# A change to a kernel

A Trainium2 kernel in raw Bass. Each change is traced through the code before it is run; then its result is given, and at the end why.

## The inputs

The reference program's inputs, by name, type and shape:

~~~text
L0_attn_x: float32 [1, 1024, 256]
L0_attn_Wq: float32 [256, 256]
L0_attn_Wk: float32 [64, 256]
L0_attn_Wv: float32 [64, 256]
L0_attn_Wo: float32 [256, 256]
L0_ffn_w_gate: float32 [256, 8]
L0_ffn_w1: float32 [8, 256, 512]
L0_ffn_w3: float32 [8, 256, 512]
L0_ffn_w2: float32 [8, 512, 256]
L1_attn_in_proj_w: float32 [10272, 256]
L1_attn_conv_w: float32 [6144, 1, 4]
L1_attn_conv_b: float32 [6144]
L1_attn_dt_bias: float32 [32]
L1_attn_A_log: float32 [32]
L1_attn_D: float32 [32]
L1_attn_norm_w: float32 [4096]
L1_attn_out_proj_w: float32 [256, 4096]
L1_ffn_w_gate: float32 [256, 1024]
L1_ffn_w_up: float32 [256, 1024]
L1_ffn_w_down: float32 [1024, 256]
~~~

## The kernel

This version passes the check below. Parts that the changes do not touch are left out, as marked.

~~~python
from contextlib import ExitStack
import concourse.bass as bass
from concourse import mybir
F32 = mybir.dt.float32
F32R = mybir.dt.float32r
BF16 = mybir.dt.bfloat16
U32 = mybir.dt.uint32
I32 = mybir.dt.int32
ALU = mybir.AluOpType
ACT = mybir.ActivationFunctionType
AX_X = mybir.AxisListType.X
P = 128
D = 256
S = 1024
TT = S // P
KD = D // P
BANK = 512
LN_EPS = 1e-5
class Space:
    def __init__(self, nc, ctx, prefix):
        self.nc, self.ctx, self.prefix, self.sems = nc, ctx, prefix, []
    def sb(self, name, shape, dt=F32):
        return self.ctx.enter_context(self.nc.sbuf_tensor(f"{self.prefix}_{name}", shape, dt))
    def ps(self, name, shape, dt=F32):
        return self.ctx.enter_context(self.nc.psum_tensor(f"{self.prefix}_{name}", shape, dt))
    def sem(self, name):
        self.sems.append(self.ctx.enter_context(self.nc.semaphore(f"{self.prefix}_{name}")))
        return self.sems[-1]
# ... lines 29 to 47 left out
        last = nc.vector.bn_stats(stats[:, t, :], x[:, t, :])
    return last
class LayerNorm:
    def __init__(self, sp, stats, banks, keep_f32=True, parts=None):
        self.banks = banks
        self.stats = stats
# ... lines 54 to 56 left out
        self.eps = sp.sb("ln_eps", [P, 1])
# ... lines 58 to 68 left out
    PAIRS = TT // 2
# ... lines 70 to 76 left out
        for half in range(2):
# ... lines 78 to 92 left out
        for half in range(2):
# ... lines 94 to 118 left out
EXPERTS = 8
# ... lines 120 to 128 left out
def moe_layer(nc, xres, stats, ident, route, w_gate, w1, w3, w2, rows, sums, pool_dma, tag):
    with ExitStack() as ctx:
        sp = Space(nc, ctx, tag)
# ... lines 132 to 134 left out
        eps = sp.sb("eps", [P, 1])
# ... lines 136 to 151 left out
        more = sp.sb("more_than", [P, EXPERTS, EXPERTS])
        count = sp.sb("items_of", [P, EXPERTS])
        upto = sp.sb("items_up_to", [P, EXPERTS])
        before = sp.sb("items_before", [P, EXPERTS])
# ... lines 156 to 179 left out
        out_ps = [sp.ps(f"out{b}", [P, BANK]) for b in range(2)]
# ... lines 181 to 234 left out
        def _(dve):
            step = 0
            def then(ins):
                nonlocal step
                step += 1
                ins.then_inc(q["router"], 1)
                dve.wait_ge(q["router"], step)
# ... lines 242 to 329 left out
            def weigh(i):
                b = i % 2
                dve.wait_ge(q["out_done"], i + 1)
                if i == 0:
                    dve.wait_ge(q["slot_w_done"], 1)
                if i >= 2:
                    dve.wait_ge(summed, 16 * (i - 1))
                nc.vector.tensor_scalar(y[b][:], out_ps[b][:, 0:D], slot_w[:, i:i + 1], None, ALU.mult).then_inc(q["y_done"], 1)
# ... lines 338 to 498 left out
def attention_layer(nc, xres, stats, ident, cos_t, sin_t, w_qkv, w_o, tag):
    with ExitStack() as ctx:
        sp = Space(nc, ctx, tag)
# ... lines 502 to 529 left out
        turn_ps = sp.ps("turn", [P, 4, P])
# ... lines 531 to 534 left out
        wh, wl = sp.sem("w_hi_done"), sp.sem("w_lo_done")
# ... lines 536 to 546 left out
        fin = sp.sem("added")
# ... lines 548 to 953 left out
def sparse_ffn_layer(nc, xres, stats, ident, w_gate, w_up, w_down, tag, is_last=False):
    with ExitStack() as ctx:
        sp = Space(nc, ctx, tag)
# ... lines 957 to 959 left out
        eps = sp.sb("eps", [P, 1])
# ... lines 961 to 984 left out
        out_ps = sp.ps("out", [P, D])
        w_parts = (("gate", 0), ("up", 0), ("gate", 1), ("up", 1), ("down", 0))
        loaded = {(n, c): sp.sem(f"{n}{c}_loaded") for n, c in w_parts}
        w_hi_done = sp.sem("w_hi_done")
        w_lo_done = {n: sp.sem(f"w_{n}_lo_done") for n in w_names}
        eps_done, mv_done, std_done, rstd_done = (sp.sem(n) for n in ("eps_done", "mv_done", "std_done", "rstd_done"))
        xn_done, x_turned, x_hi_done, x_lo_done = (sp.sem(n) for n in ("xn_done", "x_turned", "x_hi_done", "x_lo_done"))
        gate_done, up_done, silu_done, h_done = (sp.sem(n) for n in ("gate_done", "up_done", "silu_done", "h_done"))
        mag_done, sparse, steps = sp.sem("mag_done"), sp.sem("sparse"), sp.sem("sparsify_steps")
        h_turned, hT_hi_done, hT_lo_done = (sp.sem(n) for n in ("h_turned", "hT_hi_done", "hT_lo_done"))
        out_done, added = sp.sem("out_done"), sp.sem("added")
# ... lines 996 to 1024 left out
        def _(dve):
# ... lines 1026 to 1071 left out
            def add(t):
# ... lines 1073 to 1106 left out
            else:
# ... lines 1108 to 1110 left out
                dve.wait_ge(added, TT)
                token_stats(nc, stats, xres, (TT - 1,))
        @block.scalar
        def _(act):
            def split(n, c):
                act.wait_ge(loaded[n, c], 16)
                nc.scalar.copy(w_hi[n][:, :, part(n, c)], w_raw[n][:, :, part(n, c)]).then_inc(w_hi_done, 1)
            act.wait_ge(mv_done, TT)
            act.wait_ge(eps_done, 1)
            nc.scalar.activation(std[:], mv[:, :, 1], ACT.Sqrt, bias=eps[:]).then_inc(std_done, 1)
            split("gate", 0)
            split("up", 0)
            def x_high(t, b):
                act.wait_ge(x_turned, t + 1)
                nc.scalar.copy(xT_hi[b][:], xT_ps[:]).then_inc(x_hi_done, 1)
            def turned_high(t):
                for c in range(2):
# ... lines 1128 to 1130 left out
                    nc.scalar.copy(hT_hi[:, 4 * c:4 * c + 4, :], hT_ps[c][:]).then_inc(hT_hi_done, 1)
# ... lines 1132 to 1134 left out
            def body(t, b):
                first, last = static(t) and t == 0, static(t) and t == TT - 1
                for c in range(2):
                    act.wait_ge(gate_done, 2 * t + c + 1)
# ... lines 1139 to 1154 left out
        def _(pe):
            def turn_x(t, b):
# ... lines 1157 to 1161 left out
                last.then_inc(x_turned, 1)
            def ups(t, b, c, between=lambda: None):
# ... lines 1164 to 1167 left out
                for n, bank, done in (("gate", gate_ps[c], gate_done), ("up", up_ps[c], up_done)):
                    if static(t) and t == 0:
                        pe.wait_ge(w_lo_done[n], c + 1)
# ... lines 1171 to 1186 left out
            def down(t):
                pe.wait_ge(hT_lo_done, 2 * t + 2)
                if static(t) and t == 0:
                    pe.wait_ge(w_lo_done["down"], 1)
                else:
                    pe.wait_ge(added, t)
# ... lines 1193 to 1208 left out
HM = 32
PD = 128
NS_ = 128
G = 8
IN = HM * PD
# ... lines 1214 to 1216 left out
NORM_HEADS = IN // G // PD
NC = S // P
NORM_EPS = 1e-6
MASKED = -1e30
def conv_scalar(nc, out, ps, w, bias):
    return nc.scalar.activation(out, ps, ACT.Identity, bias=bias, scale=w(TAPS - 1))
# ... lines 1223 to 1225 left out
def mamba_layer(nc, xres, stats, ident, triangle, mask, in_w, conv_w, conv_b, dt_bias, a_log, d_skip, norm_w, out_w, tag):
    with ExitStack() as ctx:
        sp = Space(nc, ctx, tag)
        keep = dict(
            xhi=sp.sb("xnT_hi", [P, KD, S], F32R), xlo=sp.sb("xnT_lo", [P, KD, S], F32R),
            cT=sp.sb("cT", [P, G, S]),
            b_tok=sp.sb("b_tok", [P, G, NC - 1, NS_]),
# ... lines 1233 to 1248 stand in the diff
        dt, ncum, w_conv, b_conv = keep["dt"], keep["ncum"], keep["w_conv"], keep["b_conv"]
        wdt = sp.sb("w_dt", [P, KD, HM])
        wdt_hi = sp.sb("w_dt_hi", [P, KD, HM], F32R)
        wdt_lo = sp.sb("w_dt_lo", [P, KD, HM], F32R)
        bias = sp.sb("dt_bias", [P, HM])
        alog = sp.sb("a_log", [P, HM])
        a = sp.sb("a", [P, HM])
        tri = sp.sb("triangle", [P, P])
        ones = sp.sb("ones", [P, P])
        z = sp.sb("z", [P, NC, HM])
# ... lines 1259 to 1265 stand in the diff
        pre = [sp.sb(f"conv{n}", [P, S]) for n in range(2)]
        bT = [sp.sb(f"bT{b}", [P, S]) for b in range(2)]
        proj_ps = [sp.ps(f"proj{n}", [P, S]) for n in range(2)]
        turn_ps = [sp.ps(f"turn{n}", [P, 4, P]) for n in range(2)]
        cb_ps = [sp.ps(f"cb{n}", [P, 4, P]) for n in range(2)]
        ln = LayerNorm(sp, stats, [turn_ps_flat(t) for t in turn_ps + cb_ps], keep_f32=False, parts=(keep["xhi"], keep["xlo"]))
        small_in, wdt_in, wdt_split = sp.sem("small_in"), sp.sem("w_dt_in"), sp.sem("w_dt_split")
        w_in = [sp.sem(f"w_in{b}") for b in range(2)]
        w_hi_done, w_lo_done = sp.sem("w_hi_done"), sp.sem("w_lo_done")
# ... lines 1275 to 1280 stand in the diff
        ctx.callback(sp.clear_sems)
        block = ctx.enter_context(nc.Block())
        def edge(g):
            return (isinstance(g, int) and g == 0), (isinstance(g, int) and g == G - 1)
        def is_group(g, k):
# ... lines 1286 to 1294 left out
        def _(sync):
            sync.dma_start(wdt[:], in_w[:, DT0:DT0 + HM].rearrange("(k p) n -> p k n", p=P)).then_inc(wdt_in, 16)
# ... lines 1297 to 1299 left out
            for dst, src in small:
                sync.dma_start(dst, src).then_inc(small_in, 16)
# ... lines 1302 to 1304 left out
                    sync.dma_start(w_raw[b][:, :, n, :], src).then_inc(w_in[b], 16)
            load(0, 0)
            load(1, 1)
            load_head(sync, in_w, keep["w_raw"], 0, head_in)
            with sync.Fori(0, G // 2 - 1) as i:
# ... lines 1310 to 1319 stand in the diff
                pool.wait_ge(w_hi_done, g + 1)
                nc.gpsimd.tensor_tensor(w_lo[b][:], w_raw[b][:], f32(w_hi[b][:]), ALU.subtract).then_inc(w_lo_done, 1)
            with pool.Fori(0, G // 2) as i:
                for b in range(2):
                    low(2 * i + b, b)
            pool.wait_ge(head_split, 1)
            nc.gpsimd.tensor_tensor(keep["w_lo"][0][:], keep["w_raw"][:], f32(keep["w_hi"][0][:]),
                                    ALU.subtract).then_inc(head_split, 1)
        @block.vector
        def _(dve):
# ... lines 1330 to 1332 left out
            def then(ins):
                nonlocal n
                n += 1
                ins.then_inc(step, 1)
                dve.wait_ge(step, n)
            def step_sizes():
# ... lines 1339 to 1344 left out
                then(nc.vector.scalar_tensor_tensor(dt[:], z[:], 0.0, z2[:], ALU.max, ALU.add))
                then(nc.vector.scalar_tensor_tensor(adt[:], dt[:], -1.0, a[:].unsqueeze(1).broadcast_to(heads), ALU.mult, ALU.mult))
            def decays():
                dve.wait_ge(cum_mm, 1)
# ... lines 1349 to 1360 stand in the diff
                tile = HM + G * n + g
                for k in (2, 1, 0):
                    dve.wait_ge(first_tap, 2 * g + n + 1) if k == 2 else dve.wait_ge(tapped, 6 * g + 3 * n + 2 - k)
                    conv_tap(nc, pre[n][:], proj_ps[n][:], w(tile), k).then_inc(tapped, 1)
            def body(g, b):
                taps(g, 0)
                if is_group(g, 1):
                    decays()
                taps(g, 1)
# ... lines 1370 to 1376 stand in the diff
            nc.scalar.copy(wdt_hi[:], wdt[:]).then_inc(wdt_split, 1)
            def high(g, b):
                act.wait_ge(w_in[b], 32 * (g // 2 + 1) if isinstance(g, int) else 16 * (g - b) + 32)
                if not isinstance(g, int) or g >= 2:
                    act.wait_ge(projected, 2 * (g - 1))
                nc.scalar.copy(w_hi[b][:], w_raw[b][:]).then_inc(w_hi_done, 1)
            ln.scalar(nc, before_copies=lambda: high(0, 0))
            act.wait_ge(small_in, 7 * 16)
            def step_sizes():
                act.wait_ge(step, 2)
                nc.scalar.activation(z2[:], z2[:], ACT.Exp).then_inc(act_step, 1)
                act.wait_ge(consts, 1)
                act.wait_ge(act_step, 1)
                nc.scalar.activation(a[:], alog[:], ACT.Exp)
                nc.scalar.activation(z2[:], z2[:], ACT.Ln, bias=ones[:, 0:1]).then_inc(act_step, 1)
            def decays():
                act.wait_ge(step, 6)
                nc.scalar.activation(keep["to_end"][:], z2[:], ACT.Exp)
# ... lines 1395 to 1402 stand in the diff
                if not edge(g)[0]:
                    act.wait_ge(silu_done, 2 * g - 1 + n)
                conv_scalar(nc, pre[n][:].unsqueeze(1), proj_ps[n][:].unsqueeze(1), lambda k: w_conv[:, bass.ds(tile, 1), k],
                            b_conv[:, bass.ds(tile, 1)]).then_inc(first_tap, 1)
            def silu(g, b, n):
                act.wait_ge(tapped, 6 * g + 3 * n + 3)
# ... lines 1409 to 1414 left out
                nc.scalar.activation(out, pre[n][:].unsqueeze(1), ACT.Silu).then_inc(silu_done, 1)
            def copy_b(g):
                for half in range(2):
                    act.wait_ge(b_turned, 2 * g + half + 1)
                    c = 4 - half
                    nc.scalar.copy(b_tok[:, bass.ds(g, 1), 4 * half:4 * half + c, :],
                                   turn_ps[half][:, 0:c, :].unsqueeze(1)).then_inc(b_copied, 1)
            def copy_cb(g):
                for half in range(2):
                    act.wait_ge(cb_mm, 2 * g + half + 1)
                    nc.scalar.copy(cb[:, bass.ds(g, 1), 4 * half:4 * half + 4, :], cb_ps[half][:].unsqueeze(1)).then_inc(cb_copied, 1)
# ... lines 1426 to 1445 left out
            nc.scalar.copy(keep["w_hi"][0][:], keep["w_raw"][:]).then_inc(head_split, 1)
# ... lines 1447 to 1449 left out
        def _(pe):
            ln.tensor(nc, ident)
            def project(g, b, n):
                pe.wait_ge(w_lo_done, g + 1)
                pe.wait_ge(tapped, 6 * g - 3 + 3 * n) if not edge(g)[0] else None
# ... lines 1455 to 1462 left out
            def turn_b(g, b):
                pe.wait_ge(silu_done, 2 * g + 1)
                if is_group(g, 1):
                    pe.wait_ge(cumT_done, 2)
# ... lines 1467 to 1491 left out
            def running_sums():
                pe.wait_ge(consts, 1)
                pe.wait_ge(step, 4)
                flat = cb_ps[1][:].rearrange("p c n -> p (c n)")
                rhs = adt[:].rearrange("p c h -> p (c h)")
# ... lines 1497 to 1507 stand in the diff
                project(g, b, 0)
                if is_group(g, 1):
                    running_sums()
                if not first:
# ... lines 1512 to 1520 left out
            turn_b(G - 1, 1)
            products(G - 1, 1)
def load_head(sync, in_w, w_raw, n, loaded):
    for m, col in enumerate((X0, 0)):
        src = in_w[:, bass.ds(col + n * PD, PD)].rearrange("(k p) n -> p k n", p=P)
# ... lines 1526 to 1544 stand in the diff
        states = sp.sb("states", [P, NC - 1, PD])
        v = sp.sb("v", [P, NORM_HEADS + 2, S])
# ... lines 1547 to 1574 stand in the diff
        PAIRS = TT // 2
        OUT_PAIRS = ((0, None), (1, 2), (3, None), (None, None))
        SUMS = NORM_HEADS - 1
        def is_at(n, k):
            return isinstance(n, int) and n == k
        def after(n, k):
            return not isinstance(n, int) or n >= k
        def v_row(j):
            jn = j % NORM_HEADS
            return jn + 2 if jn >= 2 else 2 * (j // NORM_HEADS) + jn
        def heads(eng, body):
            for n in range(G):
                body(n, n, n // NORM_HEADS)
            with eng.Fori(1, HM // G - 1) as i:
                for j in range(G):
                    body(i * G + j, j, i * (G // NORM_HEADS) + j // NORM_HEADS)
            for n in range(HM - G, HM):
# ... lines 1592 to 1598 stand in the diff
                load_head(sync, in_w, w_raw, n, w_in[b])
            def load_out(gw):
                if after(gw, 1):
                    sync.wait_ge(q["out_mm"], PAIRS * gw)
                src = out_w[bass.ds(gw * NORM_HEADS * PD, NORM_HEADS * PD), :].rearrange("(j p) d -> p j d", p=P)
                sync.dma_start(w_out[:], src).then_inc(w_out_in, 16)
# ... lines 1605 to 1615 stand in the diff
        @block.gpsimd
# ... lines 1617 to 1635 stand in the diff
            def xend_of(n):
                if after(n, 1):
                    pool.wait_ge(q["state_mm"], n)
                for half in range(2):
                    cs = slice(4 * half, min(4 * half + 4, NC - 1))
                    pool.wait_ge(q["xdt_done"], 2 * n + half + 1)
                    nc.gpsimd.tensor_tensor(xend[:, cs, :], xdt[:, cs, :], to_end[:, cs, bass.ds(n, 1)]
                                            .broadcast_to([P, cs.stop - cs.start, PD]), ALU.mult).then_inc(q["xend_done"], 1)
            def sum_squares(n, j, gw):
                jn = j % NORM_HEADS
                if jn:
                    pool.wait_ge(q["squared"], n + 1)
                    pool.wait_ge(q["summed"], SUMS * gw + jn - 1)
                    nc.gpsimd.tensor_tensor(squares[:], squares[:], gs[j % 2][:], ALU.add).then_inc(q["summed"], 1)
            def scale_out(gw):
                pool.wait_ge(w_out_in, 16 * (gw + 1))
                nc.gpsimd.tensor_tensor(w_out[:], w_out[:], norm_w[:, bass.ds(gw * NORM_HEADS, NORM_HEADS)]
                                        .unsqueeze(2).broadcast_to([P, NORM_HEADS, D]), ALU.mult).then_inc(q["w_out_scaled"], 1)
# ... lines 1654 to 1670 stand in the diff
        def _(dve):
            def w(n):
                return lambda k: w_conv[:, bass.ds(n, 1), k]
            def tap(n, j, k):
                if k == 2:
                    dve.wait_ge(q["first_tap"], n + 1)
                else:
                    dve.wait_ge(q["tapped"], 3 * n + 2 - k)
                conv_tap(nc, xs[j % 2][:], proj_ps[:], w(n), k).then_inc(q["tapped"], 1)
            def scale_x(n):
                for half in range(2):
                    dve.wait_ge(q["x_turned"], 2 * n + half + 1)
                    if after(n, 1):
                        dve.wait_ge(q["state_mm"], n)
                        dve.wait_ge(q["xend_done"], 2 * n)
                    nc.vector.tensor_tensor(xdt[:, 4 * half:4 * half + 4, :], turn_ps[half][:],
                                            dt[:, 4 * half:4 * half + 4, bass.ds(n, 1)].broadcast_to([P, 4, PD]),
                                            ALU.mult).then_inc(q["xdt_done"], 1)
            def weigh(n, g, half):
                cs = slice(4 * half, 4 * half + 4)
                dve.wait_ge(q["decay_done"], 2 * n + half + 1)
                nc.vector.tensor_tensor(decay[:, cs, :], decay[:, cs, :], cb[:, g, cs, :], ALU.mult).then_inc(q["weighed"], 1)
            def scan_state(n, c):
                new = turn_ps[c // 4][:, c % 4, :]
                if c == 0:
                    dve.wait_ge(q["state_mm"], n + 1)
                    if after(n, 1):
                        dve.wait_ge(q["y_mm"], n)
                    nc.vector.tensor_copy(states[:, 0, :], new).then_inc(q["state_done"], 1)
                else:
                    dve.wait_ge(q["state_done"], (NC - 1) * n + c)
# ... lines 1702 to 1712 stand in the diff
                    dve.wait_ge(q["out_mm"], PAIRS * gw)
                nc.vector.tensor_tensor(v[:, v_row(j), :], xs[b][:], gs[b][:], ALU.mult).then_inc(q["v_done"], 1)
            def copy_sums(gw):
                dve.wait_ge(q["norm_mm"], gw + 1)
                if after(gw, 1):
                    dve.wait_ge(q["std_done"], gw)
                nc.vector.tensor_copy(sums[:], turn_ps[1][:, 3, 0:TT]).then_inc(q["sums_done"], 1)
            def norm(gw):
# ... lines 1721 to 1729 stand in the diff
                    last = nc.vector.scalar_tensor_tensor(xres[:, t, :], out[:, m, :], rnorm[:, t:t + 1],
                                                          xres[:, t, :], ALU.mult, ALU.add)
                last.then_inc(q["added"], 1)
            def body(n, j, gw):
# ... lines 1734 to 1756 stand in the diff
            for k in (2, 1, 0):
                tap(0, 0, k)
            scale_x(0)
            for half in range(2):
                weigh(0, 0, half)
# ... lines 1762 to 1764 left out
            for p in range(PAIRS):
                add_out(G - 1, p, tail_ps[p])
                dve.wait_ge(q["added"], PAIRS * (G - 1) + p + 1)
                token_stats(nc, stats, xres, (2 * p, 2 * p + 1))
        @block.scalar
        def _(act):
            def high(n, b):
                act.wait_ge(w_in[b], 32 * ((n + 1) // 2) if isinstance(n, int) else 16 * (n + b))
                if after(n, 2):
                    act.wait_ge(q["gate_projected"], n - 1)
                nc.scalar.copy(w_hi[b][:], w_raw[:]).then_inc(q["w_hi_done"], 1)
            def tap(n, j):
                act.wait_ge(q["x_projected"], n + 1)
                if after(n, 2):
                    act.wait_ge(q["v_done"], n - 1)
                conv_scalar(nc, xs[j % 2][:].unsqueeze(1), proj_ps[:].unsqueeze(1), lambda k: w_conv[:, bass.ds(n, 1), k],
                            b_conv[:, bass.ds(n, 1)]).then_inc(q["first_tap"], 1)
            def x_of(n, j):
                act.wait_ge(q["tapped"], 3 * n + 3)
                nc.scalar.activation(xs[j % 2][:], xs[j % 2][:], ACT.Silu).then_inc(q["x_done"], 1)
            def gate_of(n, j, gw):
                act.wait_ge(q["gate_projected"], n + 1)
                jn2 = (j - 2) % NORM_HEADS
                if after(n, 2):
                    if jn2 == 0:
                        act.wait_ge(q["v_done"], n - 1)
# ... lines 1791 to 1809 stand in the diff
                act.wait_ge(q["v_done"], n + 1)
                if jn == 0 and after(n, 1):
                    act.wait_ge(q["norm_mm"], gw)
                nc.scalar.activation((gs[j % 2] if jn else squares)[:], v[:, v_row(j), :], ACT.Square).then_inc(q["squared"], 1)
            def norm(gw):
                act.wait_ge(q["sums_done"], gw + 1)
                if after(gw, 1):
                    act.wait_ge(q["rnorm_done"], gw)
# ... lines 1818 to 1838 stand in the diff
        @block.tensor
        def _(pe):
            def project(n, j, m):
                b = j % 2
                if m == 0:
                    if after(n, 1):
                        pe.wait_ge(q["w_lo_done"], n)
                    if after(n, 1):
                        pe.wait_ge(q["gate_done"], n)
                else:
                    pe.wait_ge(q["tapped"], 3 * n + 3)
                for half in range(2):
                    cols = slice(half * BANK, (half + 1) * BANK)
                    for k in range(KD):
# ... lines 1853 to 1869 stand in the diff
                    pe.wait_ge(q["sums_done"], gw)
                if after(n, 1):
                    pe.wait_ge(q["state_done"], (NC - 1) * n)
                for half in range(2):
# ... lines 1874 to 1876 left out
                    last.then_inc(q["x_turned"], 1)
            def in_chunks(n):
                if after(n, 1):
                    pe.wait_ge(q["y_done"], n)
                for c in range(NC):
                    if c % 4 == 0:
                        pe.wait_ge(q["weighed"], 2 * n + c // 4 + 1)
                        pe.wait_ge(q["xdt_done"], 2 * n + c // 4 + 1)
                    last = nc.tensor.matmul(y_ps[:, c * P:(c + 1) * P], xdt[:, c, :], decay[:, c, :],
                                            start=(c % 4 == 0), stop=False, skip_group_check=True)
                last.then_inc(q["in_chunk"], 1)
            def new_states(n, g, sums_of):
                for c in range(NC - 1):
                    if c % 4 == 0:
                        pe.wait_ge(q["xend_done"], 2 * n + c // 4 + 1)
# ... lines 1892 to 1895 left out
                last.then_inc(q["state_mm"], 1)
            def from_states(n):
                pe.wait_ge(q["state_done"], (NC - 1) * (n + 1))
                pe.wait_ge(q["cgrow_done"], n + 1)
                for c in range(1, NC):
                    last = nc.tensor.matmul(y_ps[:, c * P:(c + 1) * P], states[:, c - 1, :], cgrow[:, (c - 1) * P:c * P],
                                            start=False, stop=True, skip_group_check=True)
                last.then_inc(q["y_mm"], 1)
            def norm_sums(gw):
                pe.wait_ge(q["summed"], SUMS * (gw + 1))
                for t in range(TT):
# ... lines 1907 to 1920 stand in the diff
                                            w_out[:, jn, :], start=(jn == 0), stop=(jn == NORM_HEADS - 1))
                if m == 1:
                    last.then_inc(q["out_mm"], 1)
            def body(n, j, gw):
                b = (j // NORM_HEADS + 1) % 2
                pairs = OUT_PAIRS[j % NORM_HEADS] if after(gw, 1) else (None, None)
# ... lines 1927 to 1954 stand in the diff
            for p in range(PAIRS):
                for m in range(2):
                    project_out(G - 1, (G - 1) % 2, p, m, tail_ps[p])
                if p == 0:
                    norm_sums(G - 1)
def routing_tables(nc, keep, xres, ident, stats, x, ident_in, triangle, places):
# ... lines 1961 to 1964 left out
    with ExitStack() as ctx:
        sp = Space(nc, ctx, "main")
# ... lines 1967 to 1977 left out
        def _(sync):
            sync.dma_start(xres[:], x.rearrange("b (t p) d -> p (b t) d", p=P)).then_inc(loaded, 16)
            sync.dma_start(ident[:], ident_in).then_inc(loaded, 16)
            sync.dma_start(eights[:], places.partition_broadcast(P)).then_inc(loaded, 16)
            sync.dma_start(upper_f[:], triangle).then_inc(upper_in, 16)
            sync.wait_ge(cleared, 1)
            for n in range(2):
                for scratch in route["dram"][n]:
                    sync.dma_start(scratch[S:ROWS, :], zeros[:]).then_inc(spare_rows, 16)
# ... lines 1987 to 1989 left out
        def _(pool):
            nc.gpsimd.memset(zeros[:], 0.0).then_inc(cleared, 1)
            nc.gpsimd.iota(counted[:], [[1, P]], base=0, channel_multiplier=0).then_inc(made, 1)
            nc.gpsimd.iota(tokens[:], [[0, CHOICES], [P, TT]], base=1, channel_multiplier=1).then_inc(made, 1)
            nc.gpsimd.iota(spares[:], [[0, 1]], base=S + 1, channel_multiplier=1).then_inc(made, 1)
# ... lines 1995 to 2008 left out
def macaron_kernel(nc, x, out, ident_in, triangle, mask, places, cos_t, sin_t, moe_gate, moe_w1, moe_w3, moe_w2,
                   w_qkv, w_o, ffn_gate, ffn_up, ffn_down, in_w, conv_w, conv_b, dt_bias, a_log, d_skip, norm_w, out_w):
    with ExitStack() as ctx:
        sp = Space(nc, ctx, "main")
        xres = sp.sb("residual", [P, TT, D])
        ident = sp.sb("ident", [P, P])
        stats = sp.sb("token_stats", [P, TT, 6])
# ... lines 2016 to 2028 left out
        with nc.Block() as block:
            @block.sync
            def _(sync):
                sync.dma_start(out.rearrange("b (t p) d -> p (b t) d", p=P), xres[:]).then_inc(stored, 16)
# ... lines 2033 to 2039 left out
    half = np.arange(ROT, dtype=np.float32)
# ... lines 2041 to 2071 left out
~~~

## The check

Each version is built for the chip and then run in the instruction-level simulator with its race detector on. The run must end, and the outputs must be finite and agree with the reference within bounds. A version can fail by a data race, a semaphore race, a deadlock, NaN or inf, wrong values, a read of memory that it has not written, or a refusal by the build. The simulator fills memory that was never written with NaN and refuses most reads of bytes that still belong to an earlier tile.

## Change 1, to the kernel above

~~~diff
--- before.py
+++ after.py
@@ -1233,16 +1233,17 @@
             cb=sp.sb("cb", [P, G, NC, P]),
             dt=sp.sb("dt", [P, NC, HM]), ncum=sp.sb("neg_cum", [P, NC, HM]),
             to_end=sp.sb("decay_to_end", [P, NC, HM]), chunk_decay=sp.sb("chunk_decay", [P, NC, HM]),
-            cumT=sp.sb("cumT", [P, S], F32R),
+            cum_all=sp.sb("cum_all", [P, S]),
             w_conv=sp.sb("w_conv", [P, CONV_TILES, TAPS]), b_conv=sp.sb("b_conv", [P, CONV_TILES]),
             d_skip=sp.sb("d_skip", [P, HM]), norm_w=sp.sb("norm_w", [P, HM]),
             w_raw=sp.sb("w_in", [P, KD, 2, P]),
             w_hi=[sp.sb(f"w_in_hi{b}", [P, KD, 2, P], F32R) for b in range(2)],
             w_lo=[sp.sb(f"w_in_lo{b}", [P, KD, 2, P], F32R) for b in range(2)],
         )
-        prepare(nc, xres, stats, ident, triangle, in_w, conv_w, conv_b, dt_bias, a_log, d_skip, norm_w, keep, tag + "_prep")
-        scan_heads(nc, xres, stats, ident, mask, in_w, out_w, keep, tag + "_scan")
-def prepare(nc, xres, stats, ident, triangle, in_w, conv_w, conv_b, dt_bias, a_log, d_skip, norm_w, keep, tag):
+        cums = nc.dram_tensor(f"{tag}_cums", (HM, S), F32).ap()
+        prepare(nc, xres, stats, ident, triangle, in_w, conv_w, conv_b, dt_bias, a_log, d_skip, norm_w, cums, keep, tag + "_prep")
+        scan_heads(nc, xres, stats, ident, in_w, out_w, cums, keep, tag + "_scan")
+def prepare(nc, xres, stats, ident, triangle, in_w, conv_w, conv_b, dt_bias, a_log, d_skip, norm_w, cums, keep, tag):
     with ExitStack() as ctx:
         sp = Space(nc, ctx, tag)
         cT, b_tok, cb = keep["cT"], keep["b_tok"], keep["cb"]
@@ -1259,7 +1260,8 @@
         z2 = sp.sb("z2", [P, NC, HM])
         adt = sp.sb("a_dt", [P, NC, HM])
         total = sp.sb("total", [P, NC, HM])
-        cstack = sp.sb("cum_stack", [P, NC, P])
+        cum_tok = sp.sb("cum_tok", [P, NC, HM])
+        cum_rows = sp.sb("cum_rows", [HM, S])
         w_raw = [sp.sb(f"w_bc{b}", [P, KD, 2, P]) for b in range(2)]
         w_hi = [sp.sb(f"w_bc_hi{b}", [P, KD, 2, P], F32R) for b in range(2)]
         w_lo = [sp.sb(f"w_bc_lo{b}", [P, KD, 2, P], F32R) for b in range(2)]
@@ -1275,6 +1277,7 @@
         dt_mm, cum_mm, cum_turned = sp.sem("dt_mm"), sp.sem("cum_mm"), sp.sem("cum_turned")
         step, act_step, cumT_done = sp.sem("vector_step"), sp.sem("scalar_step"), sp.sem("cumT_done")
         consts = sp.sem("consts")
+        cums_stored, cum_in = sp.sem("cums_stored"), sp.sem("cum_in")
         head_in, head_split = sp.sem("head_in"), sp.sem("head_split")
         projected, first_tap, tapped, silu_done = (sp.sem(n) for n in ("projected", "first_tap", "tapped", "silu_done"))
         b_turned, b_copied, cb_mm, cb_copied = (sp.sem(n) for n in ("b_turned", "b_copied", "cb_mm", "cb_copied"))
@@ -1310,10 +1313,14 @@
                 for b in range(2):
                     sync.wait_ge(w_lo_done, 2 * i + b + 1)
                     load(2 * i + b + 2, b)
+            sync.wait_ge(cumT_done, 2)
+            sync.dma_start(cums, cum_rows[:]).then_inc(cums_stored, 16)
+            sync.wait_ge(cums_stored, 16)
+            sync.dma_start(keep["cum_all"][:], cums[0, :].partition_broadcast(P)).then_inc(cum_in, 16)
+            sync.wait_ge(cum_in, 16)
         @block.gpsimd
         def _(pool):
             nc.gpsimd.memset(ones[:], 1.0).then_inc(consts, 1)
-            nc.gpsimd.memset(cstack[:], 0.0).then_inc(consts, 1)
             pool.wait_ge(wdt_split, 1)
             nc.gpsimd.tensor_tensor(wdt_lo[:], wdt[:], f32(wdt_hi[:]), ALU.subtract).then_inc(wdt_split, 1)
             def low(g, b):
@@ -1349,12 +1356,10 @@
                 flat = cb_ps[1][:].rearrange("p c n -> p (c n)")
                 cum = flat[:, 0:NC * HM].rearrange("p (c h) -> p c h", h=HM)
                 tot = flat[:, NC * HM:2 * NC * HM].rearrange("p (c h) -> p c h", h=HM)
-                dve.wait_ge(consts, 2)
                 then(nc.vector.tensor_scalar(ncum[:], cum, -1.0, None, ALU.mult))
                 nc.vector.tensor_copy(total[:], tot)
-                nc.vector.tensor_copy(cstack[:, :, 0:HM].bitcast(F32R), cum)
+                nc.vector.tensor_copy(cum_tok[:], cum)
                 then(nc.vector.tensor_tensor(z2[:], tot, ncum[:], ALU.add))
-                then(nc.vector.tensor_tensor(cstack[:, :, HM:2 * HM], cum, cstack[:, :, 0:HM], ALU.subtract))
             def w(tile):
                 return lambda k: w_conv[:, bass.ds(tile, 1), k]
             def taps(g, n):
@@ -1370,7 +1375,7 @@
                 if is_group(g, 0):
                     step_sizes()
             groups(dve, body)
-            dve.wait_ge(step, 7)
+            dve.wait_ge(step, 6)
         @block.scalar
         def _(act):
             act.wait_ge(wdt_in, 16)
@@ -1395,8 +1400,8 @@
                 nc.scalar.activation(keep["chunk_decay"][:], total[:], ACT.Exp)
                 for half in range(2):
                     act.wait_ge(cum_turned, half + 1)
-                    nc.scalar.copy(keep["cumT"][:, half * BANK:(half + 1) * BANK],
-                                   turn_ps[half][:].rearrange("p c n -> p (c n)")).then_inc(cumT_done, 1)
+                    nc.scalar.copy(cum_rows[:, half * BANK:(half + 1) * BANK],
+                                   turn_ps[half][0:HM].rearrange("p c n -> p (c n)")).then_inc(cumT_done, 1)
             def tap(g, n):
                 tile = HM + G * n + g
                 act.wait_ge(projected, 2 * g + n + 1)
@@ -1497,11 +1502,11 @@
                 nc.tensor.matmul(flat[:, 0:NC * HM], tri[:], rhs, start=True, stop=True)
                 nc.tensor.matmul(flat[:, NC * HM:2 * NC * HM], ones[:], rhs, start=True, stop=True).then_inc(cum_mm, 1)
             def turn_sums():
-                pe.wait_ge(step, 7)
+                pe.wait_ge(step, 6)
                 pe.wait_ge(b_copied, 2)
                 for half in range(2):
                     for c in range(4):
-                        last = nc.tensor.transpose(turn_ps[half][:, c, :], cstack[:, 4 * half + c, :], ident)
+                        last = nc.tensor.transpose(turn_ps[half][0:HM, c, :], cum_tok[:, 4 * half + c, :], ident)
                     last.then_inc(cum_turned, 1)
             def body(g, b):
                 first = edge(g)[0]
@@ -1526,19 +1531,19 @@
         sync.dma_start(w_raw[:, :, m, :], src).then_inc(loaded, 16)
 def turn_ps_flat(t):
     return t[:].rearrange("p c n -> p (c n)")
-def scan_heads(nc, xres, stats, ident, mask, in_w, out_w, keep, tag):
+def scan_heads(nc, xres, stats, ident, in_w, out_w, cums, keep, tag):
     with ExitStack() as ctx:
         sp = Space(nc, ctx, tag)
         xhi, xlo, cT, b_tok, cb = (keep[n] for n in ("xhi", "xlo", "cT", "b_tok", "cb"))
         dt, ncum, to_end, chunk_decay = (keep[n] for n in ("dt", "ncum", "to_end", "chunk_decay"))
-        cumT, w_conv, b_conv, d_skip, norm_w = (keep[n] for n in ("cumT", "w_conv", "b_conv", "d_skip", "norm_w"))
+        cum_all = keep["cum_all"]
+        w_conv, b_conv, d_skip, norm_w = (keep[n] for n in ("w_conv", "b_conv", "d_skip", "norm_w"))
         w_raw, w_hi, w_lo = keep["w_raw"], keep["w_hi"], keep["w_lo"]
         w_out = sp.sb("w_out", [P, NORM_HEADS, D])
         xs = [sp.sb(f"x{b}", [P, S]) for b in range(2)]
         gs = [sp.sb(f"gate{b}", [P, S]) for b in range(2)]
         xdt = sp.sb("x_dt", [P, NC, PD])
         xend = sp.sb("x_to_end", [P, NC - 1, PD])
-        sel = sp.sb("select", [P, P], F32R)
         grow = sp.sb("exp_cum", [P, S])
         cgrow = sp.sb("c_exp_cum", [P, S - P])
         decay = sp.sb("decay", [P, NC, P])
@@ -1547,28 +1552,25 @@
         squares = sp.sb("squares", [P, S])
         ones = sp.sb("ones", [P, 2])
         eps = sp.sb("eps", [P, 1])
+        landed = sp.sb("landed", [P, 1])
         sums = sp.sb("sums", [P, TT])
         std = sp.sb("std", [P, TT])
         rnorm = sp.sb("rnorm", [P, TT])
-        bmask = sp.sb("mask", [P, P], BF16)
-        bident = sp.sb("ident_bf16", [P, P], BF16)
-        mask_f32 = decay[:, 0, :]
         proj_ps = sp.ps("proj", [P, S])
         turn_ps = [sp.ps(f"turn{n}", [P, 4, P]) for n in range(2)]
         y_ps = sp.ps("y", [P, S])
-        cum_ps = sp.ps("cum", [P, 4, P])
-        out_ps = sp.ps("out", [P, 2, D])
-        tail_ps = [out_ps] + [proj_ps[:, n * BANK:(n + 1) * BANK].rearrange("p (m d) -> p m d", m=2) for n in range(2)]
-        tail_ps.append(cum_ps[:].rearrange("p (m c) n -> p m (c n)", m=2))
-        names = ("w_hi_done", "w_lo_done", "w_out_scaled", "consts", "selected", "x_projected", "first_tap", "tapped",
-                 "x_done", "gate_projected", "gate_done", "x_turned", "xdt_done", "xend_done", "cum_spread",
-                 "grow_done", "cum_masked", "decay_done", "cgrow_done", "weighed", "in_chunk", "state_mm",
+        out_ps = [sp.ps(f"out{b}", [P, 2, D]) for b in range(2)]
+        spare = [proj_ps[:, n * BANK:(n + 1) * BANK].rearrange("p (m d) -> p m d", m=2) for n in range(2)]
+        tail_ps = [out_ps[0], out_ps[1], *spare]
+        names = ("w_hi_done", "w_lo_done", "w_out_scaled", "consts", "x_projected", "first_tap", "tapped",
+                 "x_done", "gate_projected", "gate_done", "x_turned", "xdt_done", "xend_done",
+                 "grow_done", "decay_done", "cgrow_done", "weighed", "masked", "in_chunk", "state_mm",
                  "state_done", "y_mm", "y_done", "v_done", "squared", "summed", "norm_mm", "sums_done", "std_done",
                  "rnorm_done", "out_mm", "added")
         q = {n: sp.sem(n) for n in names}
         w_in = [sp.sem(f"w_in{b}") for b in range(2)]
         w_out_in = sp.sem("w_out_in")
-        mask_in = sp.sem("mask_in")
+        cum_in, grow_in = sp.sem("cum_in"), sp.sem("grow_in")
         ctx.callback(sp.clear_sems)
         block = ctx.enter_context(nc.Block())
         LAST = HM - 1
@@ -1592,7 +1594,15 @@
                 body(n, n % G, n // NORM_HEADS)
         @block.sync
         def _(sync):
-            sync.dma_start(mask_f32, mask).then_inc(mask_in, 16)
+            def spread(n, dst, landed):
+                sync.dma_start(dst[:].unsqueeze(1), cums[bass.ds(n, 1), :].partition_broadcast(P)).then_inc(landed, 16)
+            def load_cum(n):
+                sync.wait_ge(q["decay_done"], 2 * n)
+                spread(n, cum_all, cum_in)
+            def load_grow(n):
+                if after(n, 1):
+                    sync.wait_ge(q["cgrow_done"], n)
+                spread(n, grow, grow_in)
             def load(n, b):
                 if after(n, 2):
                     sync.wait_ge(q["w_lo_done"], n - 1)
@@ -1605,11 +1615,15 @@
             for n in range(G):
                 if n:
                     load(n, n % 2)
+                    load_cum(n)
+                load_grow(n)
                 if n == NORM_HEADS + 1:
                     load_out(0)
             with sync.Fori(1, HM // G) as i:
                 for j in range(G):
                     load(i * G + j, j % 2)
+                    load_cum(i * G + j)
+                    load_grow(i * G + j)
                     if j % NORM_HEADS == 1:
                         load_out(2 * i - 1 + j // NORM_HEADS)
             load_out(G - 1)
@@ -1617,19 +1631,18 @@
         def _(pool):
             nc.gpsimd.memset(ones[:], 1.0).then_inc(q["consts"], 1)
             nc.gpsimd.memset(eps[:], NORM_EPS).then_inc(q["consts"], 1)
-            nc.gpsimd.tensor_copy(bident[:], ident).then_inc(q["consts"], 1)
-            pool.wait_ge(mask_in, 16)
-            nc.gpsimd.tensor_copy(bmask[:], mask_f32).then_inc(q["consts"], 1)
+            masked_fill = nc.gpsimd.to_reg(MASKED)
             def low(n, b):
                 pool.wait_ge(q["w_hi_done"], n)
                 nc.gpsimd.tensor_tensor(w_lo[b][:], w_raw[:], f32(w_hi[b][:]), ALU.subtract).then_inc(q["w_lo_done"], 1)
-            def select(n):
+            def mask_later(n):
                 if after(n, 1):
-                    pool.wait_ge(q["cum_spread"], 2 * n)
-                nc.gpsimd.tensor_tensor(sel[:], ident[:, bass.ds(n, 1)].broadcast_to([P, P]),
-                                        ident[:, bass.ds(n + HM, 1)].broadcast_to([P, P]), ALU.add).then_inc(q["selected"], 1)
+                    pool.wait_ge(cum_in, 16 * n)
+                nc.gpsimd.tensor_tensor(landed[:], eps[:], eps[:], ALU.add)
+                nc.gpsimd.affine_select(cum_all[:], cum_all[:], [[0, NC], [1, P]], ALU.is_ge, masked_fill, base=0,
+                                        channel_multiplier=-1).then_inc(q["masked"], 1)
             def cgrow_of(n, g):
-                pool.wait_ge(q["grow_done"], 2 * n + 2)
+                pool.wait_ge(q["grow_done"], n + 1)
                 if after(n, 1):
                     pool.wait_ge(q["y_mm"], n)
                 nc.gpsimd.tensor_tensor(cgrow[:], cT[:, g, P:], grow[:, P:], ALU.mult).then_inc(q["cgrow_done"], 1)
@@ -1654,17 +1667,19 @@
             def body(n, j, gw):
                 if not (is_at(n, LAST) or is_at(n, LAST - 1)):
                     low(n + 2, j % 2)
-                    select(n + 2)
                 if j % NORM_HEADS == NORM_HEADS - 1:
                     scale_out(gw)
                 if not is_at(n, LAST):
                     cgrow_of(n + 1, (j + 1) % G)
+                    if not is_at(n, LAST - 1):
+                        mask_later(n + 2)
                     xend_of(n + 1)
                 sum_squares(n, j, gw)
             low(1, 1)
-            select(0)
+            pool.wait_ge(q["consts"], 2)
+            mask_later(0)
             cgrow_of(0, 0)
-            select(1)
+            mask_later(1)
             xend_of(0)
             heads(pool, body)
         @block.vector
@@ -1702,11 +1717,13 @@
                     nc.vector.scalar_tensor_tensor(states[:, c, :], states[:, c - 1, :],
                                                    chunk_decay[:, c, bass.ds(n, 1)], new,
                                                    ALU.mult, ALU.add).then_inc(q["state_done"], 1)
-            def finish(n, j, gw):
-                b, jn = j % 2, j % NORM_HEADS
+            def skip(n, j):
+                b = j % 2
                 dve.wait_ge(q["y_mm"], n + 1)
                 nc.vector.scalar_tensor_tensor(xs[b][:], xs[b][:], d_skip[:, bass.ds(n, 1)], y_ps[:],
                                                ALU.mult, ALU.add).then_inc(q["y_done"], 1)
+            def gated(n, j, gw):
+                b, jn = j % 2, j % NORM_HEADS
                 dve.wait_ge(q["y_done"], n + 1)
                 dve.wait_ge(q["gate_done"], n + 1)
                 if jn == 2 and after(gw, 1):
@@ -1721,9 +1738,10 @@
                 dve.wait_ge(q["std_done"], gw + 1)
                 nc.vector.reciprocal(rnorm[:], std[:]).then_inc(q["rnorm_done"], 1)
                 dve.wait_ge(q["rnorm_done"], gw + 1)
-            def add_out(gw, p, out=out_ps):
+            def add_out(gw, p, out=None):
                 if p is None:
                     return
+                out = out_ps[p % 2] if out is None else out
                 dve.wait_ge(q["out_mm"], PAIRS * gw + p + 1)
                 for m in range(2):
                     t = 2 * p + m
@@ -1734,23 +1752,21 @@
                 pairs = OUT_PAIRS[j % NORM_HEADS] if after(gw, 1) else (None, None)
                 more = not is_at(n, LAST)
                 if more:
-                    tap(n + 1, j + 1, 2)
-                    tap(n + 1, j + 1, 1)
+                    for k in (2, 1, 0):
+                        tap(n + 1, j + 1, k)
                 for c in range(NC - 1):
                     scan_state(n, c)
-                    if more and c == 1:
-                        tap(n + 1, j + 1, 0)
-                    if more and c == 3:
-                        weigh(n + 1, (j + 1) % G, 0)
                 if pairs[0] == 0:
                     copy_sums(gw - 1)
                 if pairs[1] is not None:
                     add_out(gw - 1, pairs[0])
                 if more:
-                    weigh(n + 1, (j + 1) % G, 1)
-                finish(n, j, gw)
-                if not is_at(n, LAST):
+                    for half in range(2):
+                        weigh(n + 1, (j + 1) % G, half)
+                skip(n, j)
+                if more:
                     scale_x(n + 1)
+                gated(n, j, gw)
                 if pairs[0] == 0:
                     norm(gw - 1)
                 add_out(gw - 1, pairs[0] if pairs[1] is None else pairs[1])
@@ -1791,19 +1807,16 @@
                     else:
                         act.wait_ge(q["summed"], SUMS * (gw - (j % NORM_HEADS < 2)) + jn2)
                 nc.scalar.activation(gs[j % 2][:], proj_ps[:], ACT.Silu).then_inc(q["gate_done"], 1)
-            def grow_of(n, half):
-                act.wait_ge(q["cum_spread"], 2 * n + half + 1)
-                if after(n, 1):
-                    act.wait_ge(q["cgrow_done"], n)
-                nc.scalar.activation(grow[:, half * BANK:(half + 1) * BANK], cum_ps[:].rearrange("p c n -> p (c n)"),
-                                     ACT.Exp).then_inc(q["grow_done"], 1)
+            def grow_of(n):
+                act.wait_ge(grow_in, 16 * (n + 1))
+                nc.scalar.activation(grow[:], grow[:], ACT.Exp).then_inc(q["grow_done"], 1)
             def decay_of(n, half):
-                act.wait_ge(q["cum_masked"], 2 * n + half + 1)
+                act.wait_ge(q["masked"], n + 1)
                 if after(n, 1):
                     act.wait_ge(q["in_chunk"], n)
-                for c in range(4):
-                    m = 4 * half + c
-                    last = nc.scalar.activation(decay[:, m, :], cum_ps[:, c, :], ACT.Exp, bias=ncum[:, m, bass.ds(n, 1)])
+                for m in range(4 * half, 4 * half + 4):
+                    last = nc.scalar.activation(decay[:, m, :], cum_all[:, m * P:(m + 1) * P], ACT.Exp,
+                                                bias=ncum[:, m, bass.ds(n, 1)])
                 last.then_inc(q["decay_done"], 1)
             def square(n, j, gw):
                 jn = j % NORM_HEADS
@@ -1818,21 +1831,21 @@
                 nc.scalar.activation(std[:], sums[:], ACT.Sqrt, bias=eps[:], scale=1.0 / (NORM_HEADS * PD)).then_inc(q["std_done"], 1)
             def ahead(n, j, gw, norm_of=None):
                 tap(n, j)
+                grow_of(n)
                 for half in range(2):
-                    grow_of(n, half)
                     decay_of(n, half)
-                if norm_of is not None:
-                    norm(norm_of)
                 if after(n, 1) and not is_at(n, LAST):
                     high(n + 1, 1 - j % 2)
                 x_of(n, j)
                 gate_of(n, j, gw)
+                if norm_of is not None:
+                    norm(norm_of)
             def body(n, j, gw):
                 if not is_at(n, LAST):
                     ahead(n + 1, j + 1, gw + (j % NORM_HEADS == NORM_HEADS - 1), gw - 1 if j % NORM_HEADS == 0 and after(n, 1) else None)
                 square(n, j, gw)
             high(1, 1)
-            act.wait_ge(q["consts"], 4)
+            act.wait_ge(q["consts"], 2)
             ahead(0, 0, 0)
             heads(act, body)
             norm(G - 1)
@@ -1853,17 +1866,6 @@
                         last = matmul3(nc, proj_ps[:, cols], (w_hi[b][:, k, m, :], w_lo[b][:, k, m, :]),
                                        (xhi[:, k, cols], xlo[:, k, cols]), start=(k == 0), stop=(k == KD - 1))
                 last.then_inc(q[("x_projected", "gate_projected")[m]], 1)
-            def spread(n, half):
-                if half == 0:
-                    pe.wait_ge(q["selected"], n + 1)
-                if half or after(n, 1):
-                    pe.wait_ge(q["decay_done"], 2 * n + half)
-                nc.tensor.matmul(cum_ps[:].rearrange("p c n -> p (c n)"), sel[:], cumT[:, half * BANK:(half + 1) * BANK],
-                                 start=True, stop=True).then_inc(q["cum_spread"], 1)
-            def mask_out(n, half):
-                pe.wait_ge(q["grow_done"], 2 * n + half + 1)
-                nc.tensor.matmul(cum_ps[:], bident[:], bmask[:].unsqueeze(1).broadcast_to([P, 4, P]),
-                                 start=False, stop=True, skip_group_check=True).then_inc(q["cum_masked"], 1)
             def turn(n, j, gw):
                 pe.wait_ge(q["x_done"], n + 1)
                 if after(gw, 1) and (j - 1) % NORM_HEADS == 0:
@@ -1907,14 +1909,17 @@
                     last = nc.tensor.matmul(turn_ps[1][:, 3, t:t + 1], squares[:, t * P:(t + 1) * P], ones[:, 0:1],
                                             start=True, stop=True)
                 last.then_inc(q["norm_mm"], 1)
-            def project_out(gw, b, p, m, out=out_ps):
+            def project_out(gw, b, p, m, out=None):
                 if p is None:
                     return
                 if p == 0 and m == 0:
                     pe.wait_ge(q["w_out_scaled"], gw + 1)
                     pe.wait_ge(q["v_done"], NORM_HEADS * (gw + 1))
-                if m == 0 and out is out_ps and (p or after(gw, 1)):
-                    pe.wait_ge(q["added"], PAIRS * gw + p)
+                if m == 0 and out is None and (p >= 2 or after(gw, 1)):
+                    pe.wait_ge(q["added"], PAIRS * gw + p - 1)
+                if m == 0 and out is not None and p == 0:
+                    pe.wait_ge(q["added"], PAIRS * gw)
+                out = out_ps[p % 2] if out is None else out
                 cols = slice((2 * p + m) * P, (2 * p + m + 1) * P)
                 for jn in range(NORM_HEADS):
                     last = nc.tensor.matmul(out[:, m, :], v[:, v_row(b * NORM_HEADS + jn), cols],
@@ -1927,28 +1932,19 @@
                 more = not is_at(n, LAST)
                 if more:
                     project(n + 1, j + 1, 0)
-                    spread(n + 1, 0)
                 in_chunks(n)
                 new_states(n, j, gw - 1 if pairs[0] == 0 else None)
+                for m in range(2):
+                    project_out(gw - 1, b, pairs[0], m)
                 if more:
-                    mask_out(n + 1, 0)
-                project_out(gw - 1, b, pairs[0], 0)
-                if more:
-                    spread(n + 1, 1)
-                project_out(gw - 1, b, pairs[0], 1)
-                if more:
-                    mask_out(n + 1, 1)
                     project(n + 1, j + 1, 1)
                 from_states(n)
                 if more:
                     turn(n + 1, j + 1, gw)
                 for m in range(2):
                     project_out(gw - 1, b, pairs[1], m)
-            pe.wait_ge(q["consts"], 4)
+            pe.wait_ge(q["consts"], 2)
             project(0, 0, 0)
-            for half in range(2):
-                spread(0, half)
-                mask_out(0, half)
             project(0, 0, 1)
             turn(0, 0, 0)
             heads(pe, body)
~~~

### Trace

1. Diff in order.
   - `cumT` (F32R) becomes `cum_all` [P, S]. A DRAM tensor `cums` (HM, S) is added and passed to both stages.
   - Prep: `cstack` becomes `cum_tok` [P, NC, HM] and `cum_rows` [HM, S]. Semaphores `cums_stored` and `cum_in` are added, the sync tail stores and reloads, and the pool memset goes.
   - Vector `decays` loses one `then`, so the final step is 6. The scalar copy writes `cum_rows`. The transposes write partitions 0:HM of `turn_ps`.
   - Scan: `sel`, `bmask`, `bident` and `cum_ps` go. `out_ps` becomes two banks. `landed`, `masked`, `cum_in` and `grow_in` appear.
   - Sync gains `load_cum` and `load_grow`, pool gains `mask_later`, and scalar `grow_of`/`decay_of` read SBUF.
   - Vector splits `finish` into `skip` and `gated`. Tensor loses `spread`/`mask_out`, and `project_out` alternates banks.

2. Prep step count. The `then` calls that remain in `decays` are `ncum` and `z2`; the removed third one was step 7. Scalar already waits `act.wait_ge(step, 6)`, and the tensor queue now does too. `cum_tok` is written before `z2` on the vector queue, which the Trainium skill gives as strict FIFO, and `z2`'s increment gives 6. The count agrees.

3. Prep transposes. Input `cum_tok[:, c, :]` is [128, 32] and output `turn_ps[half][0:HM, c, :]` is [32, 128]. The copy takes [32, 512] into half of `cum_rows`. Both `cumT_done` increments remain, so `pe.wait_ge(cumT_done, 2)` in `turn_b` is still met.

4. DRAM round trip. Does the reload see the store? `sync.wait_ge(cums_stored, 16)` stands between the two DMAs, and `sync.wait_ge(cum_in, 16)` follows the load. Head 0's row is in `cum_all` before the scan block.

5. Space. Prep: −4096 for `cstack`, +1024 and +4096, net +1 KiB per partition; `cum_all` equals `cumT` in bytes. Scan shrinks by about 1 KiB. PSUM in scan: proj 2, turn 2, y 2, out 2, which is 8 banks. The SBUF total cannot be formed from the printed lines.

6. Mask values. `affine_select` with pattern [[0, NC], [1, P]], multiplier −1 and `is_ge` keeps t − p ≥ 0 and fills with −1e30 elsewhere. `decay_of` then takes exp(cum_t + `ncum`), giving 0 above the cut. That is the causal form. GpSimd touches only SBUF here.

7. Ordering of `cum_all`. Head n's load waits `decay_done` ≥ 2n, so all reads for head n−1 are over. `mask_later(n)` waits `cum_in` ≥ 16n, and `decay_of(n)` waits `masked` ≥ n+1. Each step of the chain has its wait, with one DMA in flight per semaphore.

8. Ordering of `grow`. The load waits `cgrow_done` ≥ n, exp waits `grow_in` ≥ 16(n+1), and `cgrow_of(n)` waits `grow_done` ≥ n+1. Also chained.

9. First trips on the queues. Sync: `load_grow(0)`, `load(1)`, `load_cum(1)` (`decay_done` 2), `load_grow(1)` (`cgrow_done` 1). Pool: `low(1)`, `mask_later(0)`, `cgrow_of(0)` giving `cgrow_done` 1, `mask_later(1)`, `xend_of(0)`. Scalar `ahead(0)` does exp, then `decay_of(0)` on `masked` 1, so `decay_done` reaches 2 and `cum_in` 16. Start-up advances.

10. Pool in body n: `low(n+2)`, then `scale_out` where j % 4 == 3, then `cgrow_of(n+1)`, `mask_later(n+2)`, `xend_of(n+1)`. Body 0 brings `cgrow_done` to 2, body 1 to 3, body 2 to 4. `mask_later(4)` in body 2 needs `cum_in` 64 from `load_cum(4)`, which waits `decay_done` 8, that is `decay_of(3)` in scalar body 2. That closes.

11. The new waits on sync now stand in front of `load_out`. Can they hold it back too long? NORM_HEADS = 4096 // 8 // 128 = 4, so `if n == NORM_HEADS + 1: load_out(0)` runs at n = 5, after `load(5)`, `load_cum(5)` and `load_grow(5)`.
    - `load(5)` waits `w_lo_done` ≥ 4, met by `low(4)` in pool body 2.
    - `load_cum(5)` waits `decay_done` ≥ 10, from `decay_of(4)` in scalar body 3; it needs `masked` 5, given by `mask_later(4)` in pool body 2.
    - `load_grow(5)` runs `sync.wait_ge(q["cgrow_done"], n)` with n = 5.

12. Who gives the fifth `cgrow_done`? `cgrow_of(0)` gives 1, so the fifth comes from `cgrow_of(4)`, issued in pool body 3 (n+1 = 4). In that body, j = 3 and j % 4 == 3, so `scale_out(0)` comes first and runs `pool.wait_ge(w_out_in, 16 * (gw + 1))` with gw = 3 // 4 = 0, a wait for 16.

13. Who gives `w_out_in` its first 16? Only `load_out` increments it, and `load_out(0)` sits on sync after `load_grow(5)`. So sync waits for `cgrow_done` 5 and pool, still before `cgrow_of(4)`, waits for `w_out_in` 16. Could another queue supply either? `cgrow_done` is incremented only in `cgrow_of`, `w_out_in` only in `load_out`. The cycle has no exit. Before the change, sync at n = 5 waited only for `w_lo_done` 4 before `load_out(0)`, so the old order was free of it.

14. Remaining places. `project_out` with two banks: p ≥ 2 or a later group waits `added` ≥ 4·gw + p − 1, which is the add of the pair two back in the same bank. The tail's p = 0 waits `added` ≥ 4·(G−1), covering both out banks. `skip` before `scale_x`, then `gated`, leaves `xs[b]` guarded by `y_done`. Scalar's `norm` moved after `gate_of` affects only heads with gw ≥ 1, beyond the stop.

15. Weighing. The values and buffer chains hold up in the printed lines. The cycle of steps 11 to 13 depends only on queue order and counts, so it occurs on every schedule, at pool body 3 against sync n = 5. No earlier fault was found. The forecast is that the kernel stops with sync and pool waiting on each other.

Verdict before the run: it deadlocks (chance of passing: 3 in 100).

### Result

The version deadlocked.

~~~text
DeadlockException: Deadlock detected!
simulate(): machine quiescent with 42 timeline(s) still parked — deadlock:
  core 0 I-12193: parked on SemWait { wait: SyncWait { sync_type: semaphore, id: 182, ant_name: Some("ssm_scan_cgrow_done"), wait_mode: sem_ge_imm, wait_value: Some(5), wait_reg: None }, receive_overhead_ns: 0 }
  core 0 I-12496: parked on SemWait { wait: SyncWait { sync_type: semaphore, id: 163, ant_name: Some("ssm_scan_w_out_in"), wait_mode: sem_ge_imm, wait_value: Some(16), wait_reg: None }, receive_overhead_ns: 35 }
  core 0 I-13187: parked on SemWait { wait: SyncWait { sync_type: semaphore, id: 178, ant_name: Some("ssm_scan_state_mm"), wait_mode: sem_ge_imm, wait_value: Some(5), wait_reg: None }, receive_overhead_ns: 11 }
  core 0 I-14928: parked on SemWait { wait: SyncWait { sync_type: semaphore, id: 161, ant_name: Some("ssm_scan_grow_in"), wait_mode: sem_ge_imm, wait_value: Some(96), wait_reg: None }, receive_overhead_ns: 8 }
  core 0 I-16329: parked on SemWait { wait: SyncWait { sync_type: semaphore, id: 185, ant_name: Some("ssm_scan_xend_done"), wait_mode: sem_ge_imm, wait_value: Some(9), wait_reg: None }, receive_overhead_ns: 29 }
[cut]
~~~

## Trying a fix

Steps 11 to 13 found it. In the cut message, sync's parked wait is `ssm_scan_cgrow_done` 5 and pool's is `ssm_scan_w_out_in` 16. The loop repeats the slip at `j % NORM_HEADS == 1`. `load_out` must precede both new spreads at those heads.

~~~diff
--- before.py
+++ after.py
@@ -1616,15 +1616,15 @@
                 if n:
                     load(n, n % 2)
+                    if n == NORM_HEADS + 1:
+                        load_out(0)
                     load_cum(n)
                 load_grow(n)
-                if n == NORM_HEADS + 1:
-                    load_out(0)
             with sync.Fori(1, HM // G) as i:
                 for j in range(G):
                     load(i * G + j, j % 2)
+                    if j % NORM_HEADS == 1:
+                        load_out(2 * i - 1 + j // NORM_HEADS)
                     load_cum(i * G + j)
                     load_grow(i * G + j)
-                    if j % NORM_HEADS == 1:
-                        load_out(2 * i - 1 + j // NORM_HEADS)
             load_out(G - 1)
         @block.gpsimd
~~~

For group gw, `load_out` now follows `load(4*gw + 5)`, which needs only pool body 4*gw + 2. Its `out_mm` wait ends in tensor body 4*gw + 2, before anything needs the two later spreads. Pool body 4*gw + 3 can then pass `scale_out`. Counts and space are unchanged. The risk is a fault beyond head 5 that the stop hid, in the moved `norm` or the alternating output banks; their printed waits appear to hold. Chance of passing: 84 in 100.

The patched version passed the check.

The run confirms that both moves together remove the cycle; neither was tested alone, and the patched version was not run on a chip. It cures the fault and holds the spreads back by no further count: `load_cum(4*gw + 5)` already waits for `in_chunks(4*gw + 3)`, after the `out_mm` count. "must precede both new spreads" is too strong: `load_grow` alone closes the cycle. "For group gw" fails for gw = 7, whose `load_out(G - 1)` ends the queue.

## Why change 1 failed

The rule is from the code: each stream issues in order, so waits that form a closed loop never end. Before the change sync had only `load(5)`'s wait for `w_lo_done` 4 ahead of `load_out(0)`, met from pool body 2. A chip would likely hang too; the Trainium skill lists an unsatisfiable set of semaphore waits as a cause of hangs.

The trace in hindsight. The trace's forecast was right. Steps 11 to 13 decided it and hold. Recounted: `cgrow_done` reaches 4 after pool body 2; `load_cum(5)` needs `decay_done` 10; scan PSUM is 8 banks; prep grows by 1024 bytes. The twin of the cycle in the `Fori` loop went unmentioned: at n = 9, `load_grow(9)` needs `cgrow_of(8)`, behind `scale_out(1)` in pool body 7. The passing run of the patched version settles that the buffer chains of steps 7 and 8 and the bank waits of step 14 pass the check. The total left open in step 5 fitted, since the program was built.

To carry over. When waits are added to a queue that also issues an unrelated load, list each later item on that queue, find who needs it, and check that the producer of the new wait does not stand behind that consumer, in its own queue or through waits on other queues. Repeat this for the unrolled trips and the loop.
